# A change to a kernel

A Trainium2 kernel in Tile. Each change is traced through the code before it is run; then its result is given, and at the end why.

## The inputs

From the reference program:

~~~python
kernel_name = 'mk_adj_resnorm_d2_adj_512_c99611'
def setup_inputs(seed: int = 0):
    np.random.seed(seed)
    _w = jnp.asarray
    def _rec_inputs():
        import jax
        import jax.numpy as jnp
        _gk = jax.random.key(seed)
        x = -0.0002928 + 1 * jax.random.normal(jax.random.fold_in(_gk, 1), (128, 128, 512), jnp.float32)
        _a = jax.random.bernoulli(jax.random.fold_in(_gk, 2), 0.125, (128, 128, 128))
        adj = _a
        return x, adj
    x, adj = _rec_inputs()
    def _L0_gnn_setup():
        import jax, jax.numpy as jnp
        import numpy as np
        QUERY_DIM = 512
        HEADS = 4
        DIM_HEAD = 64
        INNER = HEADS * DIM_HEAD
        B, N = (4, 2048)
        key = jax.random.key(seed)
        ks = jax.random.split(key, 6)
        s = 1.0 / np.sqrt(QUERY_DIM)
        x = jax.random.normal(ks[0], (B, N, QUERY_DIM), dtype=jnp.float32)
        adjacency_mask = jax.random.randint(ks[1], (B, N, N), 0, 2) > 0
        Wq = jax.random.normal(ks[2], (QUERY_DIM, INNER), dtype=jnp.float32) * s
        Wk = jax.random.normal(ks[3], (QUERY_DIM, INNER), dtype=jnp.float32) * s
        Wv = jax.random.normal(ks[4], (QUERY_DIM, INNER), dtype=jnp.float32) * s
        Wo = jax.random.normal(ks[5], (INNER, QUERY_DIM), dtype=jnp.float32) * (1.0 / np.sqrt(INNER))
        bo = jnp.zeros((QUERY_DIM,), dtype=jnp.float32)
        return {'x': x, 'adjacency_mask': adjacency_mask, 'Wq': Wq, 'Wk': Wk, 'Wv': Wv, 'Wo': Wo, 'bo': bo}
    _L0_gnn_all = _L0_gnn_setup()
    _L0_gnn_in = {k: v for k, v in _L0_gnn_all.items() if k in ('Wq', 'Wk', 'Wv', 'Wo', 'bo', )}
    del _L0_gnn_all
    def _L1_gnn_setup():
        import jax, jax.numpy as jnp
        import numpy as np
        EMB = 512
        HEADS = 8
        HEAD_DIM = 64
        INNER = HEADS * HEAD_DIM
        B, S = (2, 2048)
        SCALE = HEAD_DIM ** (-0.5)
        MIN_SCORE = -1000000000.0
        LN_EPS = 1e-05
        key = jax.random.key(seed)
        ks = jax.random.split(key, 6)
        x = jax.random.normal(ks[0], (B, S, EMB), dtype=jnp.float32)
        graph_mask = jax.random.uniform(ks[1], (B, S, S)) < 0.05
        gamma = jnp.ones((EMB,), jnp.float32)
        beta = jnp.zeros((EMB,), jnp.float32)
        w_qkv = jax.random.normal(ks[2], (3 * INNER, EMB), jnp.float32) * EMB ** (-0.5)
        w_out = jax.random.normal(ks[3], (EMB, INNER), jnp.float32) * INNER ** (-0.5)
        b_out = jnp.zeros((EMB,), jnp.float32)
        return {'x': x, 'graph_mask': graph_mask, 'gamma': gamma, 'beta': beta, 'w_qkv': w_qkv, 'w_out': w_out, 'b_out': b_out}
    _L1_gnn_all = _L1_gnn_setup()
    _L1_gnn_in = {k: v for k, v in _L1_gnn_all.items() if k in ('gamma', 'beta', 'w_qkv', 'w_out', 'b_out', )}
    del _L1_gnn_all
    return {
        "x": x,
        "adj": adj,
        "L0_gnn_Wq": _L0_gnn_in["Wq"],
        "L0_gnn_Wk": _L0_gnn_in["Wk"],
        "L0_gnn_Wv": _L0_gnn_in["Wv"],
        "L0_gnn_Wo": _L0_gnn_in["Wo"],
        "L0_gnn_bo": _L0_gnn_in["bo"],
        "L1_gnn_gamma": _L1_gnn_in["gamma"],
        "L1_gnn_beta": _L1_gnn_in["beta"],
        "L1_gnn_w_qkv": _L1_gnn_in["w_qkv"],
        "L1_gnn_w_out": _L1_gnn_in["w_out"],
        "L1_gnn_b_out": _L1_gnn_in["b_out"],
    }
~~~

## The kernel

This version passes the check below.

~~~python
from contextlib import ExitStack
import numpy as np
import concourse.bass as bass
import concourse.tile as tile
from concourse import mybir
from concourse._compat import with_exitstack
from concourse.masks import make_identity
F32 = mybir.dt.float32
U8 = mybir.dt.uint8
AF = mybir.ActivationFunctionType
ALU = mybir.AluOpType
AX = mybir.AxisListType
PSUM = bass.MemoryType.PSUM
P = 128
D = 64
G = 2
EPS = 1e-5
NEG0 = -float(np.finfo(np.float32).max)
NEG1 = -1e9
SCALE = D ** -0.5
@with_exitstack
def kernel_body(ctx: ExitStack, tc: tile.TileContext, x, adj, wq, wk, wv, wo, bo,
                            gamma, beta, w_qkv, w_out, b_out, out):
    nc = tc.nc
    B, N, E = x.shape
    KC = E // P
    NG = B // G
    T = G * N
    INNER = (wq.shape[1], w_out.shape[1])
    HEADS = (INNER[0] // D, INNER[1] // D)
    const = ctx.enter_context(tc.tile_pool(name="const", bufs=1))
    one = ctx.enter_context(tc.tile_pool(name="one", bufs=1))
    two = ctx.enter_context(tc.tile_pool(name="two", bufs=2))
    three = ctx.enter_context(tc.tile_pool(name="three", bufs=3))
    six = ctx.enter_context(tc.tile_pool(name="six", bufs=6))
    dram = ctx.enter_context(tc.tile_pool(name="dram", bufs=2, space=bass.MemoryType.DRAM))
    ps_mm = ctx.enter_context(tc.tile_pool(name="ps_mm", bufs=4, space=PSUM))
    ps_st = ctx.enter_context(tc.tile_pool(name="ps_st", bufs=1, space=PSUM))
    ctx.enter_context(tc.manual_schedule())
    def mm_tile(name):
        return ps_mm.tile([P, 512], F32, tag="mm", name=name)
    later = []
    def flush():
        while later:
            later.pop(0)()
    R, M = {}, {}
    spare = []
    def spare_rows(pool, tag, n):
        rows_n = pool.tile([P, n, E], F32, tag=tag, name=f"raw_{tag}_{len(spare)}")
        spare.extend(rows_n[:, i] for i in range(n))
    for i in range(4):
        spare_rows(six, "r", 2)
    for tag, n in (("qk1", 4), ("v1", 2), ("xT1", 2)):
        spare_rows(one, tag, n)
    def load(g):
        if g >= NG:
            return
        R[g] = six.tile([P, G, E], F32, tag="r", name=f"r_{g}")
        M[g] = six.tile([P, G, N], U8, tag="m", name=f"m_{g}")
        nc.sync.dma_start(R[g], x[g * G:(g + 1) * G].rearrange("b n e -> n b e"))
        nc.sync.dma_start(M[g], adj[g * G:(g + 1) * G].rearrange("b i j -> i b j"))
    load(0)
    ident = const.tile([P, P], F32, name="ident")
    make_identity(nc, ident)
    eye = const.tile([P, P], U8, name="eye")
    nc.vector.tensor_copy(eye, ident)
    mhalf = const.tile([P, 4], F32, name="mhalf")
    nc.gpsimd.memset(mhalf, -0.5)
    HF = INNER[0] // 2
    w0 = const.tile([P, KC, 2, 3, HF], F32, name="w0")
    ws0 = const.tile([P, 3, KC // 2, 3, HF], F32, name="ws0")
    for i, w in enumerate((wq, wk, wv)):
        for h in range(2):
            nc.sync.dma_start(w0[:, :, h, i, :], w[:, h * HF:(h + 1) * HF].rearrange("(c p) f -> p c f", p=P))
    nc.scalar.activation(w0[:, :, :, 0, :], w0[:, :, :, 0, :], AF.Copy, scale=SCALE)
    load(1)
    wo0 = const.tile([P, INNER[0] // P, E], F32, name="wo0")
    nc.sync.dma_start(wo0, wo.rearrange("(c p) f -> p c f", p=P))
    bias0 = const.tile([P, E], F32, name="bias0")
    nc.sync.dma_start(bias0, bo[None, :].to_broadcast([P, E]))
    bias1 = const.tile([P, E], F32, name="bias1")
    nc.sync.dma_start(bias1, b_out[None, :].to_broadcast([P, E]))
    w1 = const.tile([P, KC, 3 * INNER[1]], F32, name="w1")
    wo1 = const.tile([P, INNER[1] // P, E], F32, name="wo1")
    gb_raw = const.tile([2 * KC, P], F32, name="gb_raw")
    gb = const.tile([P, 2 * KC], F32, name="gb")
    setup = []
    def load_transposed(dst, src, name, scaled=0):
        rows, cols = src.shape
        raws = []
        for r in range(rows // P):
            raw = spare.pop(0)
            nc.sync.dma_start(raw, src[r * P:(r + 1) * P, :])
            raws.append(raw)
        def part(r):
            raw = raws[r]
            pt = mm_tile(f"{name}t_{r}")
            for c in range(cols // P):
                nc.tensor.transpose(pt[:, c * P:(c + 1) * P], raw[:, c * P:(c + 1) * P], ident)
            to = dst[:, :, r * P:(r + 1) * P]
            pt = pt.rearrange("p (c f) -> p c f", f=P)
            if r * P < scaled:
                nc.scalar.activation(to, pt, AF.Copy, scale=SCALE)
            elif r % 2:
                nc.scalar.copy(to, pt)
            else:
                nc.vector.tensor_copy(to, pt)
        setup.extend(lambda r=r: part(r) for r in range(rows // P))
    nc.sync.dma_start(gb_raw[:KC], gamma.rearrange("(c p) -> c p", p=P))
    nc.sync.dma_start(gb_raw[KC:], beta.rearrange("(c p) -> c p", p=P))
    def turn_gamma_beta():
        pt = mm_tile("gb_t")
        nc.tensor.transpose(pt[:, :2 * KC], gb_raw, ident[:2 * KC, :2 * KC])
        nc.vector.tensor_copy(gb, pt[:, :2 * KC])
    I1 = INNER[1]
    KH = KC // 2
    w1qk = w1[:, :, :2 * I1].rearrange("p c (t h f) -> p c t h f", t=2, h=2)
    w1v = w1[:, :, 2 * I1:].rearrange("p c (h f) -> p c h f", h=2)
    wsqk = const.tile([P, 3, KH, 2, I1 // 2], F32, name="wsqk")
    wsv = const.tile([P, 3, KH, I1 // 2], F32, name="wsv")
    def weight_sums():
        for w, ws in ((w1qk, wsqk), (w1v, wsv)):
            for c in range(KH):
                if w is w1qk:
                    b11, b12 = w[:, c, :, 0], w[:, c, :, 1]
                    b21, b22 = w[:, KH + c, :, 0], w[:, KH + c, :, 1]
                else:
                    b11, b12 = w[:, c, 0], w[:, c, 1]
                    b21, b22 = w[:, KH + c, 0], w[:, KH + c, 1]
                combine(b11, b12, b21, b22, ws[:, 0, c], ws[:, 1, c], ws[:, 2, c])
    def combine(b11, b12, b21, b22, t2, t3, t4):
        nc.vector.tensor_sub(t3, b22, b12)
        nc.vector.tensor_sub(b12, b12, b11)
        nc.vector.tensor_sub(t2, b22, b12)
        nc.vector.tensor_sub(t4, b21, t2)
    def weight_sums_0():
        combine(*(w0[:, c:c + KH, h].rearrange("p c t f -> p c (t f)") for c in (0, KH) for h in range(2)),
                *(ws0[:, i].rearrange("p c t f -> p c (t f)") for i in range(3)))
    WSO = tuple(const.tile([P, 3, i // P // 2, E // 2], F32, name=f"wso{l}") for l, i in enumerate(INNER))
    def weight_sums_out(l):
        hk = INNER[l] // P // 2
        w = (wo0, wo1)[l]
        combine(*(w[:, c:c + hk, h * E // 2:(h + 1) * E // 2] for c in (0, hk) for h in range(2)),
                *(WSO[l][:, i] for i in range(3)))
    weight_sums_0()
    load_transposed(w1, w_qkv, "w_qkv", scaled=INNER[1])
    setup.append(turn_gamma_beta)
    setup.append(weight_sums)
    setup.append(lambda: weight_sums_out(0))
    load_transposed(wo1, w_out, "w_out")
    setup.append(lambda: weight_sums_out(1))
    WO = (wo0, wo1)
    RATIO, XT, QK, V, QKV = {}, {}, {}, {}, {}
    def put(t, name):
        scr = dram.tile(list(t.shape), F32, tag=name.split("_")[0], name=name)
        nc.sync.dma_start(scr, t)
        return scr
    def fetch(dst, scr):
        src = scr.rearrange("(a r) q x -> r q a x", r=32)
        for q in range(4):
            nc.sync.dma_start(dst[32 * q:32 * q + 32], src[:, q])
    SCR, RAW = {}, {}
    def turn(l, g):
        if not 0 <= g < NG:
            return
        t = one.tile([P, 4, G * KC * 32], F32, tag="turned_in", name=f"turned{l}_{g}")
        for b in range(G):
            nc.vector.transpose(t.rearrange("p a (b c i) -> p a b c i", b=G, c=KC)[:, :, b],
                                R[g][:, b].rearrange("p (c a i) -> p a c i", a=4, i=32))
        SCR[l] = put(t, f"scr{l}_{g}")
    def arrive(l, g):
        if not 0 <= g < NG:
            return
        RAW[l] = one.tile([P, 4, G, KC, 32], F32, tag="raw", name=f"raw{l}_{g}")
        fetch(RAW[l].rearrange("p a b c i -> p a (b c i)"), SCR[l])
    def first_transposed():
        xT = XT[0, 0] = one.tile([P, KC, T], F32, tag="xT0", name="xT0_0")
        for b in range(G):
            pt = mm_tile(f"xt_{b}")
            for c in range(KC):
                nc.tensor.transpose(pt[:, c * N:(c + 1) * N], R[0][:, b, c * P:(c + 1) * P], ident)
            (nc.scalar.copy, nc.vector.tensor_copy)[b](xT[:, :, b * N:(b + 1) * N],
                                                       pt.rearrange("p (c n) -> p c n", c=KC))
        sums(0, 0)
    def in_order(g):
        if not 0 <= g < NG:
            return
        xT = XT[0, g] = one.tile([P, KC, T], F32, tag="xT0", name=f"xT0_{g}")
        for b in range(G):
            nc.scalar.copy(xT[:, :, b * N:(b + 1) * N].rearrange("p c (a j) -> p a c j", a=4),
                           RAW[0][:, :, b])
        sums(0, g)
    def finish(g):
        if not 0 <= g < NG:
            return
        raw = RAW[1]
        xT = XT[1, g] = one.tile([P, KC, T], F32, tag="xT1", name=f"xT1_{g}")
        for c in range(KC):
            nc.scalar.activation(xT[:, c, :].rearrange("p (b a j) -> p b a j", b=G, a=4),
                                 raw[:, :, :, c, :].rearrange("p a b j -> p b a j"),
                                 AF.Identity, bias=gb[:, KC + c:KC + c + 1], scale=gb[:, c:c + 1])
        sums(1, g)
    def sums(l, g):
        xs = XS[l, g] = one.tile([P, 4, KH, N], F32, tag=f"xs{l}", name=f"xs{l}_{g}")
        halves_sums(xs, XT[l, g].rearrange("p (h c) (b n) -> p b h c n", h=2, b=2))
    def halves_sums(xs, a):
        s1, s2, s3, s4 = (xs[:, i] for i in range(4))
        for o, a0, a1, op in ((s1, a[:, 1, 0], a[:, 1, 1], ALU.add),
                              (s2, s1, a[:, 0, 0], ALU.subtract),
                              (s4, a[:, 0, 1], s2, ALU.subtract),
                              (s3, a[:, 0, 0], a[:, 1, 0], ALU.subtract)):
            nc.gpsimd.tensor_tensor(o, a0, a1, op=op)
    XS, ACC, EV = {}, {}, {}
    INTO = {1: ("a", True), 2: ("c", True), 6: ("a", False), 5: ("f", True), 7: ("a", False),
            4: ("a", False), 3: ("f", False)}
    def product(kind, g, i):
        if not 0 <= g < NG:
            return
        xT = XT[1, g].rearrange("p (h c) (b n) -> p b h c n", h=2, b=2)
        xs = XS[1, g]
        left = {1: xT[:, 0, 0], 2: xT[:, 0, 1], 3: xs[:, 3], 4: xT[:, 1, 1], 5: xs[:, 0],
                6: xs[:, 1], 7: xs[:, 2]}[i]
        w, ws = (w1qk, wsqk) if kind == "qk" else (w1v, wsv)
        def right(c):
            return {1: lambda: w[:, c, :, 0] if kind == "qk" else w[:, c, 0],
                    2: lambda: w[:, KH + c, :, 0] if kind == "qk" else w[:, KH + c, 0],
                    3: lambda: w[:, KH + c, :, 1] if kind == "qk" else w[:, KH + c, 1],
                    4: lambda: ws[:, 2, c], 5: lambda: w[:, c, :, 1] if kind == "qk" else w[:, c, 1],
                    6: lambda: ws[:, 0, c], 7: lambda: ws[:, 1, c]}[i]()
        which, first = INTO[i]
        if first and which == "c":
            ACC[kind, which] = mm_tile(f"{kind}{which}_{g}")
        elif first:
            ACC[kind, which] = ps_st.tile([P, 512], F32, tag=which, name=f"{kind}{which}_{g}")
        acc = ACC[kind, which]
        if kind == "qk":
            todo = [(acc[:, (t * 2 + j) * P:(t * 2 + j + 1) * P], right(c)[:, t, j * P:(j + 1) * P],
                     left[:, c], c) for t in range(2) for j in range(2) for c in range(KH)]
        else:
            todo = [(acc[:, :I1 // 2], left[:, c], right(c), c) for c in range(KH)]
        for n, (o, lhsT, rhs, c) in enumerate(todo):
            nc.tensor.matmul(o, lhsT, rhs, start=first and n == 0, stop=n == len(todo) - 1,
                             skip_group_check=True)
        taken(kind, g, i, acc)
    def taken(kind, g, i, acc):
        if i == 1:
            if kind == "qk":
                QK[1, g] = one.tile([P, 2 * I1 // P, T], F32, tag="qk1", name=f"qk1_{g}")
            else:
                V[1, g] = one.tile([P, G, I1], F32, tag="v1", name=f"v1_{g}")
        n = 512 if kind == "qk" else I1 // 2
        src = acc[:, :n]
        def whole(b, h):
            if kind == "qk":
                return QK[1, g].rearrange("p (t h j) n -> p t h j n", t=2, h=2)[:, :, h, :, b * N:(b + 1) * N]
            return V[1, g][:, b, h * n:(h + 1) * n]
        def like(ap, b, h):
            return ap.rearrange("p (t j n) -> p t j n", t=2, j=2) if kind == "qk" else ap
        if i in (1, 5, 6):
            e = one.tile([P, 512], F32, tag=f"e{i}", name=f"e{kind}{i}_{g}")[:, :n]
            EV[kind, i] = e
            nc.scalar.copy(e, src)
        elif i == 4:
            nc.scalar.copy(whole(1, 0), like(src, 1, 0))
        elif i in (2, 3, 7):
            b, h, e = {2: (0, 0, 1), 3: (0, 1, 6), 7: (1, 1, 5)}[i]
            nc.vector.tensor_add(whole(b, h), like(src, b, h), like(EV[kind, e], b, h))
    def product_0(g, *which):
        if not 0 <= g < NG:
            return
        xT = XT[0, g].rearrange("p (h c) (b n) -> p b h c n", h=2, b=2)
        xs = XS[0, g]
        for i in which:
            left = {1: xT[:, 0, 0], 2: xT[:, 0, 1], 3: xs[:, 3], 4: xT[:, 1, 1], 5: xs[:, 0],
                    6: xs[:, 1], 7: xs[:, 2]}[i]
            right = {1: w0[:, :KH, 0], 2: w0[:, KH:, 0], 3: w0[:, KH:, 1], 4: ws0[:, 2],
                     5: w0[:, :KH, 1], 6: ws0[:, 0], 7: ws0[:, 1]}[i]
            bank, first = INTO[i]
            if i == 1:
                QKV[g] = two.tile([P, G, 2, 3, P], F32, tag="qkv0", name=f"qkv0_{g}")
            if first and bank == "c":
                ACC[0, bank] = mm_tile(f"c0_{g}")
            elif first:
                ACC[0, bank] = ps_st.tile([P, 512], F32, tag=f"{bank}0", name=f"{bank}0_{g}")
            acc = ACC[0, bank]
            todo = [(t, c) for t in range(3) for c in range(KH)]
            for n, (t, c) in enumerate(todo):
                lhsT, rhs = (right[:, c, t], left[:, c]) if t < 2 else (left[:, c], right[:, c, t])
                nc.tensor.matmul(acc[:, t * P:(t + 1) * P], lhsT, rhs, start=first and n == 0,
                                 stop=n == len(todo) - 1, skip_group_check=True)
            src = acc[:, :3 * P]
            def whole(b, h):
                return QKV[g][:, b, h].rearrange("p t n -> p (t n)")
            if i in (1, 5, 6):
                EV[0, i] = one.tile([P, 3 * P], F32, tag=f"e0_{i}", name=f"e0_{i}_{g}")
                nc.scalar.copy(EV[0, i], src)
            elif i == 4:
                nc.scalar.copy(whole(1, 0), src)
            else:
                b, h, e = {2: (0, 0, 1), 3: (0, 1, 6), 7: (1, 1, 5)}[i]
                nc.vector.tensor_add(whole(b, h), src, EV[0, e])
    def out_product(l, g, *which):
        if not 0 <= g < NG:
            return
        aT, so = AT[l, g], SO[l, g]
        hk = INNER[l] // P // 2
        w, ws = WO[l], WSO[l]
        EH = E // 2
        for i in which:
            left = {1: aT[:, 0, :hk], 2: aT[:, 0, hk:], 3: so[:, 3], 4: aT[:, 1, hk:], 5: so[:, 0],
                    6: so[:, 1], 7: so[:, 2]}[i]
            right = {1: w[:, :hk, :EH], 2: w[:, hk:, :EH], 3: w[:, hk:, EH:], 4: ws[:, 2],
                     5: w[:, :hk, EH:], 6: ws[:, 0], 7: ws[:, 1]}[i]
            bank, first = INTO[i]
            if first and bank == "c":
                ACC["o", bank] = mm_tile(f"oc{l}_{g}")
            elif first:
                ACC["o", bank] = ps_st.tile([P, 512], F32, tag=(bank, f"{bank}0")[l], name=f"o{bank}{l}_{g}")
            acc = ACC["o", bank][:, :EH]
            for c in range(hk):
                nc.tensor.matmul(acc, left[:, c], right[:, c], start=first and c == 0, stop=c == hk - 1,
                                 skip_group_check=True)
            b, h = {1: (0, 0), 2: (0, 0), 6: (0, 1), 3: (0, 1), 5: (1, 1), 7: (1, 1), 4: (1, 0)}[i]
            part = R[g][:, b, h * EH:(h + 1) * EH]
            nc.vector.tensor_add(part, acc, part)
    SM, SUM, NMAX, PT, AT, SO = {}, {}, {}, {}, {}, {}
    def members(k):
        s, b = divmod(k, G)
        return [(l, g, b) for l, g in ((0, s - 1), (1, s - 3)) if 0 <= g < NG]
    def scores(k):
        both = members(k)
        made = []
        for l, g, b in both:
            H_ = HEADS[l]
            ps = [mm_tile(f"sc{l}_{g}_{b}_{s}").rearrange("p (k n) -> p k n", n=N) for s in range(2)]
            t = slice(b * N, (b + 1) * N)
            for h in range(H_):
                r = slice((h % 2) * D, (h % 2 + 1) * D)
                if l == 0:
                    q_, k_ = (QKV[g][r, b, h // 2, i, :] for i in range(2))
                else:
                    q_, k_ = (QK[1, g][r, i * H_ // 2 + h // 2, t] for i in range(2))
                nc.tensor.matmul(ps[h % 2][:, h // 2, :], q_, k_, start=True, stop=True)
            made.append((l, g, b, ps))
        return made
    def with_self(g):
        if 0 <= g < NG:
            nc.vector.tensor_tensor(M[g], M[g], eye[:, None, :].to_broadcast([P, G, N]), op=ALU.max)
    def masked(made, layer):
        for l, g, b, ps in made:
            if l != layer:
                continue
            K = HEADS[l] // 2
            mask = M[g][:, b, :]
            sm = two.tile([P, 2, K, N], F32, tag=f"sm{l}", bufs=1, name=f"sm{l}_{g}_{b}")
            nc.gpsimd.memset(sm, (NEG0, NEG1)[l])
            for s in range(2):
                nc.vector.copy_predicated(sm[:, s], mask[:, None, :].to_broadcast([P, K, N]),
                                          ps[s][:, :K, :])
            nmax = three.tile([P, 2, K], F32, tag=f"nmax{l}", name=f"nmax{l}_{g}_{b}")
            nc.vector.tensor_reduce(nmax, sm, AX.X, ALU.max, negate=True)
            total = three.tile([P, 2, K], F32, tag=f"total{l}", name=f"total{l}_{g}_{b}")
            SM[l, g, b], SUM[l, g, b], NMAX[l, g, b] = sm, total, nmax
    def exps(l, k):
        b = k % G
        g = k // G - (1, 3)[l]
        if not 0 <= g < NG:
            return
        K = HEADS[l] // 2
        sm, nmax, total = SM[l, g, b], NMAX.pop((l, g, b)), SUM[l, g, b]
        for s in range(2):
            for k in range(K):
                nc.scalar.activation(sm[:, s, k, :], sm[:, s, k, :], AF.Exp, bias=nmax[:, s, k:k + 1],
                                     accum_out=total[:, s, k:k + 1])
    def normalised(k):
        for l, g, b in members(k):
            K = HEADS[l] // 2
            sm = SM[l, g, b]
            rec = three.tile([P, 2, K], F32, tag=f"rec{l}", name=f"rec{l}_{g}_{b}")
            nc.vector.reciprocal(rec, SUM.pop((l, g, b)))
            nc.gpsimd.tensor_tensor(sm, sm, rec[:, :, :, None].to_broadcast([P, 2, K, N]),
                                    op=ALU.mult)
    def blocks(k):
        both = members(k)
        if not both:
            return
        slots = {0: (0, HEADS[0]), 1: (HEADS[0], HEADS[0] + HEADS[1])}
        t = one.tile([P, 4, sum(HEADS), 32], F32, tag="turned", name=f"turned_{k}")
        pT = one.tile([P, 4, sum(HEADS), 32], F32, tag="pT", bufs=2, name=f"pT_{k}")
        for l, g, b in both:
            lo, hi = slots[l]
            sm = SM.pop((l, g, b)).rearrange("p s k (q r) -> p q (s k) r", r=32)
            nc.vector.transpose(t[:, :, lo:hi, :], sm)
            PT[l, g, b] = pT[:, :, lo:hi, :]
        lo, hi = slots[both[0][0]][0], slots[both[-1][0]][1]
        t, pT = (u[:, :, lo:hi, :].rearrange("p a h i -> p a (h i)") for u in (t, pT))
        SCR["p"] = pT, put(t, f"scrp{hi - lo}_{k}")
    def probs_arrive(k):
        if members(k):
            fetch(*SCR["p"])
    def attend(s):
        for l, g in ((0, s - 2), (1, s - 4)):
            if not 0 <= g < NG:
                continue
            K = HEADS[l] // 2
            aT = AT[l, g] = one.tile([P, G, K, N], F32, tag=f"aT{l}", name=f"aT{l}_{g}")
            for b in range(G):
                pT = PT.pop((l, g, b))
                if l == 1 or b == 0:
                    pm = mm_tile(f"av{l}_{g}_{b}").rearrange("p (k n) -> p k n", n=N)
                for h in range(HEADS[l]):
                    i, kk = h % 2, h // 2
                    o = pm[i * D:(i + 1) * D, (b * K if l == 0 else 0) + kk, :]
                    v = (QKV[g][:, b, kk, 2, i * D:(i + 1) * D] if l == 0
                         else V[1, g][:, b, h * D:(h + 1) * D])
                    nc.tensor.matmul(o.rearrange("p (a r) -> p a r", r=32), v, pT[:, :, i * K + kk, :],
                                     start=True, stop=True)
                if l == 1:
                    nc.scalar.copy(aT[:, b], pm)
                elif b == G - 1:
                    nc.scalar.copy(aT.rearrange("p b k n -> p (b k) n"), pm)
    def out_sums(l, g):
        if not 0 <= g < NG:
            return
        K = HEADS[l] // 2
        so = SO[l, g] = one.tile([P, 4, K // 2, N], F32, tag=("so", "xs0")[l], name=f"so{l}_{g}")
        halves_sums(so, AT[l, g].rearrange("p b (h c) n -> p b h c n", h=2))
    def addend(l, g):
        if not 0 <= g < NG:
            return
        if l == 1:
            for b in range(G):
                nc.scalar.activation(R[g][:, b], R[g][:, b], AF.Copy, scale=RATIO[g][:, b:b + 1])
        nc.gpsimd.tensor_tensor(R[g], R[g], (bias0, bias1)[l][:, None, :].to_broadcast([P, G, E]),
                                op=ALU.add)
    MV = {}
    def stats(l, g, b):
        if not 0 <= g < NG:
            return
        if b == 0:
            MV[l, g] = two.tile([P, G, nc.vector.BN_AGGR_DIM], F32, tag="mv", name=f"mv{l}_{g}")
        st = three.tile([P, nc.vector.BN_STATS_DIM], F32, tag="st", name="st")
        nc.vector.bn_stats(st, R[g][:, b])
        nc.vector.bn_aggr(MV[l, g][:, b], st)
        if b == G - 1:
            roots(l, g)
    def roots(l, g):
        mv = MV[l, g]
        n = 2 - l
        ve = two.tile([P, 2, G], F32, tag="ve", name=f"ve{l}_{g}")
        nc.gpsimd.tensor_scalar_add(ve[:, 0], mv[:, :, 1], EPS)
        if l == 0:
            nc.gpsimd.tensor_scalar(ve[:, 1], mv[:, :, 1], 1.0 + EPS, EPS * EPS, op0=ALU.mult,
                                    op1=ALU.add)
        root = two.tile([P, 2, G], F32, tag="root", name=f"root{l}_{g}")
        nc.gpsimd.tensor_tensor(root[:, :n].rearrange("p i b -> p (i b)"),
                                ve[:, :n].rearrange("p i b -> p (i b)"), mhalf[:, :n * G], op=ALU.pow)
        if l == 0:
            ratio = RATIO[g] = three.tile([P, G], F32, tag="ratio", bufs=5, name=f"ratio_{g}")
            nc.gpsimd.tensor_tensor(ratio, ve[:, 1], root[:, 1], op=ALU.mult)
            nc.gpsimd.tensor_tensor(ratio, ratio, root[:, 0], op=ALU.mult)
            later.append(lambda: norms_0(g, mv, root))
        else:
            shift = two.tile([P, G], F32, tag="shift", name=f"shift_{g}")
            nc.gpsimd.tensor_tensor(shift, mv[:, :, 0], root[:, 0], op=ALU.mult)
            nc.gpsimd.tensor_scalar_mul(shift, shift, -1.0)
            later.append(lambda: norms_1(g, shift, root))
    def norms_0(g, mv, root):
        for b in range(G):
            nc.vector.tensor_scalar(R[g][:, b], R[g][:, b], mv[:, b, 0:1], root[:, 1, b:b + 1],
                                    op0=ALU.subtract, op1=ALU.mult)
    def norms_1(g, shift, root):
        for b in range(G):
            nc.scalar.activation(R[g][:, b], R[g][:, b], AF.Identity, bias=shift[:, b:b + 1],
                                 scale=root[:, 0, b:b + 1])
        nc.sync.dma_start(out[g * G:(g + 1) * G].rearrange("b n e -> n b e"), R[g])
    def step(s):
        def p(kind, *which, g=s - 2):
            for i in which:
                product(kind, g, i)
            if setup:
                setup.pop(0)()
        k = 2 * s
        if s:
            load(s + 1)
        made = scores(k)
        masked(made, 0)
        masked(made, 1)
        exps(0, k)
        addend(0, s - 2)
        with_self(s - 2)
        p("qk", 4, g=s - 3)
        product_0(s, 1)
        attend(s)
        exps(1, k)
        out_sums(0, s - 2)
        product_0(s, 5)
        p("", g=-1)
        product_0(s, 2)
        addend(1, s - 4)
        p("", g=-1)
        out_product(0, s - 2, 1, 5, 2)
        normalised(k)
        out_product(0, s - 2, 6)
        product_0(s, 6)
        p("", g=-1)
        out_product(0, s - 2, 3)
        stats(0, s - 2, 0)
        out_product(0, s - 2, 7)
        product_0(s, 3)
        p("", g=-1)
        out_product(0, s - 2, 4)
        product_0(s, 7)
        stats(0, s - 2, 1)
        p("v", 1, 5, g=s - 3)
        blocks(k)
        product_0(s, 4)
        p("v", 2, g=s - 3)
        flush()
        turn(1, s - 2)
        arrive(1, s - 2)
        probs_arrive(k)
        k += 1
        made = scores(k)
        masked(made, 0)
        p("v", 6, g=s - 3)
        out_sums(1, s - 4)
        out_product(1, s - 4, 1)
        exps(0, k)
        masked(made, 1)
        p("v", 3, g=s - 3)
        exps(1, k)
        out_product(1, s - 4, 5, 2)
        p("v", 7, g=s - 3)
        out_product(1, s - 4, 6)
        p("v", 4, g=s - 3)
        normalised(k)
        finish(s - 2)
        turn(0, s + 1)
        blocks(k)
        out_product(1, s - 4, 3)
        stats(1, s - 4, 0)
        out_product(1, s - 4, 7)
        arrive(0, s + 1)
        probs_arrive(k)
        p("qk", 1)
        p("qk", 5)
        out_product(1, s - 4, 4)
        stats(1, s - 4, 1)
        p("qk", 2)
        p("qk", 6)
        in_order(s + 1)
        flush()
        p("qk", 3, 7)
    first_transposed()
    for s in range(NG + 4):
        step(s)
    assert not setup
_INS = ['x', 'adj', 'L0_gnn_Wq', 'L0_gnn_Wk', 'L0_gnn_Wv', 'L0_gnn_Wo', 'L0_gnn_bo', 'L1_gnn_gamma',
        'L1_gnn_beta', 'L1_gnn_w_qkv', 'L1_gnn_w_out', 'L1_gnn_b_out']
_OUTS = [((128, 128, 512), 'float32')]
def kernel(**inputs):
    import numpy as _np
    import concourse.bacc as _bacc
    import concourse.tile as _tile
    from concourse import mybir as _mybir
    from concourse.bass_utils import run_bass_kernel_spmd as _run
    nc = _bacc.Bacc("TRN2", target_bir_lowering=False, num_devices=1)
    arrays, args = {}, []
    for name in _INS:
        a = _np.ascontiguousarray(inputs[name])
        arrays[f"in_{name}_dram"] = a
        args.append(nc.dram_tensor(f"in_{name}_dram", a.shape, _mybir.dt.from_np(a.dtype), kind="ExternalInput").ap())
    for i, (shape, dtype) in enumerate(_OUTS):
        dt = _mybir.dt.from_np(_np.dtype(dtype))
        args.append(nc.dram_tensor(f"out_{i}_dram", shape, dt, kind="ExternalOutput").ap())
    with _tile.TileContext(nc) as tc:
        kernel_body(tc, *args)
    r = _run(nc, [arrays], core_ids=[0])
    got = tuple(r.results[0][f"out_{i}_dram"] for i in range(len(_OUTS)))
    return got[0]
~~~

## The check

Each version is built for the chip and then run in the instruction-level simulator with its race detector on. The run must end, and the outputs must be finite and agree with the reference within bounds. A version can fail by a data race, a semaphore race, a deadlock, NaN or inf, wrong values, a read of memory that it has not written, or a refusal by the build. The simulator fills memory that was never written with NaN and refuses most reads of bytes that still belong to an earlier tile. Tile gives a tile its slot at its first write; tiles of one tag take their slots in the order in which the code first writes them, while other ready work may be reordered; a deadlock over slots is found when the kernel is built.

## Change 1, to the kernel above

~~~diff
--- before.py
+++ after.py
@@ -380,21 +380,25 @@
             nc.vector.reciprocal(rec, SUM.pop((l, g, b)))
             nc.gpsimd.tensor_tensor(sm, sm, rec[:, :, :, None].to_broadcast([P, 2, K, N]),
                                     op=ALU.mult)
-    def blocks(k):
+    def blocks(k, *layers):
         both = members(k)
         if not both:
             return
         slots = {0: (0, HEADS[0]), 1: (HEADS[0], HEADS[0] + HEADS[1])}
-        t = one.tile([P, 4, sum(HEADS), 32], F32, tag="turned", name=f"turned_{k}")
-        pT = one.tile([P, 4, sum(HEADS), 32], F32, tag="pT", bufs=2, name=f"pT_{k}")
+        if 0 in layers:
+            SCR["t"] = (one.tile([P, 4, sum(HEADS), 32], F32, tag="turned", name=f"turned_{k}"),
+                        one.tile([P, 4, sum(HEADS), 32], F32, tag="pT", bufs=2, name=f"pT_{k}"))
+        t, pT = SCR["t"]
         for l, g, b in both:
-            lo, hi = slots[l]
-            sm = SM.pop((l, g, b)).rearrange("p s k (q r) -> p q (s k) r", r=32)
-            nc.vector.transpose(t[:, :, lo:hi, :], sm)
-            PT[l, g, b] = pT[:, :, lo:hi, :]
-        lo, hi = slots[both[0][0]][0], slots[both[-1][0]][1]
-        t, pT = (u[:, :, lo:hi, :].rearrange("p a h i -> p a (h i)") for u in (t, pT))
-        SCR["p"] = pT, put(t, f"scrp{hi - lo}_{k}")
+            if l in layers:
+                lo, hi = slots[l]
+                sm = SM.pop((l, g, b)).rearrange("p s k (q r) -> p q (s k) r", r=32)
+                nc.vector.transpose(t[:, :, lo:hi, :], sm)
+                PT[l, g, b] = pT[:, :, lo:hi, :]
+        if 1 in layers:
+            lo, hi = slots[both[0][0]][0], slots[both[-1][0]][1]
+            t, pT = (u[:, :, lo:hi, :].rearrange("p a h i -> p a (h i)") for u in (t, pT))
+            SCR["p"] = pT, put(t, f"scrp{hi - lo}_{k}")
     def probs_arrive(k):
         if members(k):
             fetch(*SCR["p"])
@@ -455,20 +459,21 @@
         root = two.tile([P, 2, G], F32, tag="root", name=f"root{l}_{g}")
         nc.gpsimd.tensor_tensor(root[:, :n].rearrange("p i b -> p (i b)"),
                                 ve[:, :n].rearrange("p i b -> p (i b)"), mhalf[:, :n * G], op=ALU.pow)
+        shift = two.tile([P, G], F32, tag="shift", name=f"shift{l}_{g}")
+        nc.gpsimd.tensor_tensor(shift, mv[:, :, 0], root[:, n - 1], op=ALU.mult)
+        nc.gpsimd.tensor_scalar_mul(shift, shift, -1.0)
         if l == 0:
             ratio = RATIO[g] = three.tile([P, G], F32, tag="ratio", bufs=5, name=f"ratio_{g}")
             nc.gpsimd.tensor_tensor(ratio, ve[:, 1], root[:, 1], op=ALU.mult)
             nc.gpsimd.tensor_tensor(ratio, ratio, root[:, 0], op=ALU.mult)
-            later.append(lambda: norms_0(g, mv, root))
+            later.append(lambda: norms_0(g, mv, shift, root))
         else:
-            shift = two.tile([P, G], F32, tag="shift", name=f"shift_{g}")
-            nc.gpsimd.tensor_tensor(shift, mv[:, :, 0], root[:, 0], op=ALU.mult)
-            nc.gpsimd.tensor_scalar_mul(shift, shift, -1.0)
             later.append(lambda: norms_1(g, shift, root))
-    def norms_0(g, mv, root):
-        for b in range(G):
-            nc.vector.tensor_scalar(R[g][:, b], R[g][:, b], mv[:, b, 0:1], root[:, 1, b:b + 1],
-                                    op0=ALU.subtract, op1=ALU.mult)
+    def norms_0(g, mv, shift, root):
+        nc.vector.tensor_scalar(R[g][:, 0], R[g][:, 0], mv[:, 0, 0:1], root[:, 1, 0:1],
+                                op0=ALU.subtract, op1=ALU.mult)
+        nc.scalar.activation(R[g][:, 1], R[g][:, 1], AF.Identity, bias=shift[:, 1:2],
+                             scale=root[:, 1, 1:2])
     def norms_1(g, shift, root):
         for b in range(G):
             nc.scalar.activation(R[g][:, b], R[g][:, b], AF.Identity, bias=shift[:, b:b + 1],
@@ -497,50 +502,47 @@
         product_0(s, 5)
         p("", g=-1)
         product_0(s, 2)
-        addend(1, s - 4)
         p("", g=-1)
         out_product(0, s - 2, 1, 5, 2)
         normalised(k)
+        addend(1, s - 4)
         out_product(0, s - 2, 6)
         product_0(s, 6)
         p("", g=-1)
-        out_product(0, s - 2, 3)
+        blocks(k, 0)
+        out_product(0, s - 2, 3, 7)
         stats(0, s - 2, 0)
-        out_product(0, s - 2, 7)
         product_0(s, 3)
-        p("", g=-1)
         out_product(0, s - 2, 4)
-        product_0(s, 7)
         stats(0, s - 2, 1)
         p("v", 1, 5, g=s - 3)
-        blocks(k)
-        product_0(s, 4)
+        blocks(k, 1)
         p("v", 2, g=s - 3)
         flush()
         turn(1, s - 2)
+        product_0(s, 7)
         arrive(1, s - 2)
         probs_arrive(k)
         k += 1
         made = scores(k)
         masked(made, 0)
         p("v", 6, g=s - 3)
-        out_sums(1, s - 4)
-        out_product(1, s - 4, 1)
+        product_0(s, 4)
         exps(0, k)
         masked(made, 1)
+        exps(1, k)
         p("v", 3, g=s - 3)
-        exps(1, k)
-        out_product(1, s - 4, 5, 2)
+        out_sums(1, s - 4)
+        out_product(1, s - 4, 1, 5, 2)
         p("v", 7, g=s - 3)
-        out_product(1, s - 4, 6)
+        out_product(1, s - 4, 6, 3)
         p("v", 4, g=s - 3)
         normalised(k)
+        turn(0, s + 1)
         finish(s - 2)
-        turn(0, s + 1)
-        blocks(k)
-        out_product(1, s - 4, 3)
+        out_product(1, s - 4, 7)
         stats(1, s - 4, 0)
-        out_product(1, s - 4, 7)
+        blocks(k, 0, 1)
         arrive(0, s + 1)
         probs_arrive(k)
         p("qk", 1)
~~~

### Trace

1. Hunks in order.
- `blocks(k, *layers)`: tags "turned" (1 slot) and "pT" (2 slots), the handle `SCR["t"]`, and `put` only with layer 1.
- `roots`: `shift` is made for both layers, tag "shift" (2 slots), from `root[:, n - 1]`.
- `norms_0`: row 1 goes to ScalarE.
- `step`, first half: `addend(1)` moves later, `blocks(k, 0)` comes early, `out_product(0)` 7 joins 3, one `p("", g=-1)` goes, and `product_0` 7 and 4 move later.
- `step`, second half: `out_sums(1)` and `out_product(1, 1)` move after `product_0(s, 4)` and `masked(made, 1)`, `turn(0)` moves before `finish`, and `blocks` moves after `out_product(1, 7)` and the stats.

2. Does the split `blocks` always have its tiles? At s=0 `members` is empty for k=0,1, so both calls return. At s=1 and s=2 only layer 0 exists: `blocks(k, 0)` transposes t[:, :, 0:4], then `blocks(k, 1)` finds no layer 1 member, computes lo=0, hi=4, and puts what was written. At s=3..64 both exist: heads 0:4, then 4:12, and the put covers 0:12. At s=65 and 66 (NG=64) only layer 1 exists: `blocks(k, 0)` makes unwritten handles, and the second call writes and puts 4:12. At s=67 there are no members. No byte is put unwritten. The second half passes both layers.

3. Could "turned" or `sm` be reused too soon? `turned_k` is first written in `blocks(k, 0)`. The previous tile's last reader is its put, issued earlier in the code. `normalised(k)` precedes `blocks(k, 0)`. `sm1` is popped in `blocks(k, 1)`, and the next `sm` memsets are in the second half's `masked`, later. `exps(1, k)` for the first half also comes before `normalised(k)`. Slots follow code order.

4. Do the removed and moved `p` calls starve `setup`? The list holds 12 (w_qkv) + 1 + 1 + 1 + 4 (w_out) + 1 = 20 entries. A step now has 15 `p` calls instead of 16. Step 0 pops the twelve w_qkv parts, gamma/beta, `weight_sums` and `weight_sums_out(0)`; step 1 pops the other five. First users: `out_product(0, 0)` at s=2, `finish(0)` and `p("qk", 1)` at s=2, `out_product(1, 0)` at s=4. `assert not setup` holds.
The rows in tag "r" are eight w_qkv rows, all read in step 0, before `load(2)` in step 1. The tag "xT1" rows are read in step 1, before `finish(0)` in step 2; "v1" and "qk1" likewise.

5. PSUM accumulators: "a", "f", "a0", "f0" have one slot each. `out_product` of layer 0 takes "a"/"f", and layer 1 takes "a0"/"f0", the latter shared with `product_0`. Does the later `product_0(s, 4)` overlap `out_product(1, s - 4, 1)`? New order: `product_0` 7, scores, `p("v", 6)`, `product_0` 4 with its ScalarE evacuation, then later `out_product(1, s - 4, 1, 5, 2)`. The "a0" tile is finished first; "f0" ended at product 3. `out_product(1, 4)` precedes the next step's `product_0(s, 1)`.
For "a": qk 4 ends at the start of the step, `out_product(0, ...)` runs 1 to 4, then `p("v", 1, 5)`; v 4 precedes qk 1. No nesting. `ACC["o", ...]` is shared by layers, but layer 0 closes in the first half.

6. Do the sums stay right with the new order? The bank "a" must receive 1, 6, 7, 4 in that order, and "f" 5 then 3. `product_0`: 1, 5, 2, 6, 3, 7, 4. Layer 0 out: 1, 5, 2, 6, 3, 7, 4. Layer 1 out: the same. The first matmul in a tile alone has start set, which per the Trainium skill's PSUM page clears the whole bank's bits, so later columns overwrite and later products add. Products in other banks between them leave those bits alone.

7. The "mm" tag has four slots, and `scores` holds all four when both layers exist. Does anything take a fifth before `masked(made, 1)`? Between them in the second half are `p("v", 6)` ("a") and `product_0(s, 4)` ("a0"). Setup transposes occur only at s=0,1, when there are at most two score tiles. The "c" tile of `out_product(1, ..., 2)` now comes after both `masked` calls. That suspicion ends there.

8. Tag "xs0" is shared by `XS[0, s]` and `SO[1, s-4]`. Products 5, 6, 3 and 7 read XS; 7 is in the first half, and product 4 reads only `xT[:, 1, 1]` and `ws0`. So `out_sums(1, s - 4)` comes after the last XS read. `SO` is last read by `out_product(1, 7)`, before `in_order(s + 1)` writes the next XS. `xT0` is likewise last read by product 4, before `in_order`.

9. `QKV[s]` now gets its (1,0) block in the second half. Its first readers are `scores` at step s+1. `QKV[s-2]`, whose slot it takes, is last read by `attend(s)`, before product 2 writes first. `EV[0, 5]` is read at 7, before the next step's 5.

10. `turn(0, s + 1)` before `finish`: "turned_in" was last read by scr1's put, earlier on the queue. "raw" is written by `arrive(1)`, read by `finish(s - 2)`, and only then rewritten by `arrive(0)`. `R[s+1]` was loaded at the start of the step (at s=0, before the loop). `XT[1, s-3]` is last read by v 4, ahead of `finish`.

11. Stats: row b=0 needs 1, 2, 6, 3; row b=1 needs 5, 7, 4. In both layers `stats(.., 0)` follows 3 and `stats(.., 1)` follows 4. `addend(1, s - 4)` still precedes `out_product(1, s - 4, 1)`, which adds into R; `RATIO` has five slots for a distance of two steps.

12. Normalisation. For l=0, n=2, so `root[:, 1]` is used; for l=1, n=1, so `root[:, 0]`, as before. shift = -mean*root, and Identity gives x*root - mean*root, equal to (x-mean)*root up to rounding. The ScalarE page of the Trainium skill gives func(scale * in + bias) with [128,1] pointers, so the operands are legal; both slices are [P,1]. The uses of shift alternate layer 0, flush, layer 1, flush, so two slots are enough. `turn(1, s - 2)` follows `flush()` and reads both rows; Tile orders VectorE's read after ScalarE's write.

13. Space: no tag grows; "shift" existed with the same shape. DRAM scratch tags and sizes are unchanged. The body of `manual_schedule` is not printed; with every release preceding its successor in the code, code order itself is an acyclic order.

14. No fault is found. The riskiest new access is `out_product(1, s - 4, 1)` claiming "a0" beside the delayed `product_0(s, 4)`, closed by the latter standing before `out_sums(1, s - 4)`. The next is `SO[1]` in "xs0", closed by `product_0(s, 7)` in the first half. The forecast is a pass.

Verdict before the run: it passes the check (chance of passing: 92 in 100).

### Result

The version passed the check. It also gave the right result on a Trainium2 chip.

## Why change 1 passed

A near version deadlocked:

~~~text
DeadlockException: Deadlock detected!
Tile va_0_902 (needed by I-903, InstMatmult from kernel.py::242) is waiting for a slot of tag 'a' of pool 'ps_st' (bufs=1); all of that tag's slots are held by oa0_1_872.
If the tiles on a line above must be live at the same time, raise bufs= for their tag or give some of them another tag.
  line 582, in kernel: with _tile.TileContext(nc) as tc:
~~~

From that version to this one:

~~~diff
--- before.py
+++ after.py
@@ -511,17 +511,15 @@
         p("", g=-1)
         blocks(k, 0)
-        out_product(0, s - 2, 3)
-        p("v", 1, g=s - 3)
-        out_product(0, s - 2, 7)
+        out_product(0, s - 2, 3, 7)
         stats(0, s - 2, 0)
-        p("v", 5, g=s - 3)
         product_0(s, 3)
         out_product(0, s - 2, 4)
         stats(0, s - 2, 1)
+        p("v", 1, 5, g=s - 3)
+        blocks(k, 1)
         p("v", 2, g=s - 3)
-        product_0(s, 7)
-        blocks(k, 1)
         flush()
         turn(1, s - 2)
+        product_0(s, 7)
         arrive(1, s - 2)
         probs_arrive(k)
@@ -530,12 +528,11 @@
         masked(made, 0)
         p("v", 6, g=s - 3)
-        out_sums(1, s - 4)
-        out_product(1, s - 4, 1)
+        product_0(s, 4)
         exps(0, k)
         masked(made, 1)
-        product_0(s, 4)
         exps(1, k)
         p("v", 3, g=s - 3)
-        out_product(1, s - 4, 5, 2)
+        out_sums(1, s - 4)
+        out_product(1, s - 4, 1, 5, 2)
         p("v", 7, g=s - 3)
         out_product(1, s - 4, 6, 3)
~~~

The schedule could most easily break on the accumulators. Pool `ps_st` has `bufs=1`, and tag "a" serves both `out_product(0, ...)` and the "v" and "qk" products. A tile opened by product 1 must receive 6, 7 and 4 before another product 1 asks for the tag.

The near version placed `p("v", 1, g=s - 3)` between `out_product(0, s - 2, 3)` and `out_product(0, s - 2, 7)`. At s=3 that asks for va_0 while oa0_1 still needs 7 and 4, later in the code. The message names exactly these two tiles. Here `p("v", 1, 5, g=s - 3)` stands after `out_product(0, s - 2, 4)`, so oa0_1 has had its last matmul and its last VectorE add.

The same rule guards "a0". The near version opened `out_product(1, s - 4, 1)` before `product_0(s, 4)`, which from s=4 would nest two tiles in that one slot. The build stopped at s=3, so this second nesting is not run. Here `product_0(s, 4)` precedes `out_sums(1, s - 4)` and the whole layer 1 group.

The deciding rule is one live tile per slot, with each engine held to code order by `tc.manual_schedule()`; the slot part comes from the message and the stated check; `bufs=1`, `tc.manual_schedule()` and the order come from the code.

The trace in hindsight. The forecast was right. Step 5 decided it: it walks "a" through `out_product(0, ...)`, then `p("v", 1, 5)`, and "a0" through `product_0` 4, then the layer 1 output, and finds no nesting. Those are the two places where the near version nests.
Step 4 is false in one phrase: `"v1" and "qk1" likewise`, meaning read in step 1. The four "qk1" rows hold w_qkv parts 8 to 11, and step 0 pops all twelve w_qkv parts, so they are read in step 0. Its other counts hold: 20 entries, 15 calls per step.
Step 13 leaned on `manual_schedule`, whose body is not printed; the pass settles that this order builds, and the chip run gave right values.

To carry over. When products that accumulate in a single-slot PSUM tag are moved under `manual_schedule`, list each tag's opening and closing product across all users in code order, and check that no tile opens before the previous one has had its last matmul and read.
